# A change to a kernel

A Trainium2 kernel in raw Bass. Each change is traced through the code before it is run; then its result is given, and at the end why.

## The kernel

This version passes the check below. Parts that the changes do not touch are left out, as marked.

~~~python
import concourse.bass as bass
from concourse import mybir
from contextlib import ExitStack
P = 128
EPS = 1e-05
def macaron_kernel(nc, x, context, Wq, Wk, Wv, Wout, bout, gate_w, gate_b, expert_bias, w1, b1, w2, b2, out):
    fp32, f32r, i32, bf16 = (mybir.dt.float32, mybir.dt.float32r, mybir.dt.int32, mybir.dt.bfloat16)
    ALU = mybir.AluOpType
    ACT = mybir.ActivationFunctionType
    AX = mybir.AxisListType
    ds = bass.ds
    N = x.shape[0] * x.shape[1]
    D = x.shape[2]
    T = N // P
    KEYS = context.shape[0] * context.shape[1]
    KC = KEYS // P
    C = context.shape[2]
    H = Wq.shape[1] // D
    SCALE = float(D) ** -0.5
    SHARPEN = 1.5
    E, F = w1.shape[0], w1.shape[2]
    FC = F // P
    SLOTS = T + E - 1
    G = 4
    NG = T // G
    ROW = D + 3
    ID, SHIFT, RSTD = D, D + 1, D + 2
    x_rows = x.rearrange("b n d -> (b n) d").rearrange("(p t) d -> p t d", t=T)
    out_rows = out.rearrange("b n d -> (b n) d")
    x1 = nc.dram_tensor("x1", [N, D], fp32, kind="Internal").ap()
    REGION = T + 1
    EMPTY = SLOTS - T
    B1_EARLY = 3 * H * D // F
    slots = [nc.dram_tensor(f"slots{r}", [(E * REGION + EMPTY) * P, ROW], fp32, kind="Internal").ap()
             for r in range(2)]
    x1_rows = x1.rearrange("(p t) d -> p t d", t=T)
    ffn_dst = [x1, out_rows]
    ctx = ExitStack()
    with ctx:
        def sb(name, shape, dt, where=ctx):
            return where.enter_context(nc.sbuf_tensor(name, shape, dt))
        def sem(name):
            return ctx.enter_context(nc.semaphore(name))
        ROWS = sb("rows", [P, T, ROW], fp32)
        W1H = sb("w1_hi", [P, E, F], f32r)
        W1L = sb("w1_lo", [P, E, F], f32r)
        W2HL = sb("w2_hi_lo", [P, E, FC, 2, D], f32r)
        MH = sb("m_hi", [P, H, KEYS], f32r)
        ML = sb("m_lo", [P, H, KEYS], f32r)
        VWH = sb("vw_hi", [P, H, KC, D], f32r)
        VWL = sb("vw_lo", [P, H, KC, D], f32r)
        XN = sb("xn", [P, G, D], fp32)
        XNT = sb("xnT_or_oT", [P, G * P], fp32)
        X2 = [sb(f"x2_rows{k}", [P, G, ROW], fp32) for k in range(2)]
        IDN = sb("ident", [P, P], fp32)
        BEFORE = sb("before", [P, P], bf16)
        ONES = sb("ones", [P, P], bf16)
        FILL = sb("fill", [P, ROW], fp32)
        NHALF = sb("nhalf", [P, G], fp32)
        GWR = sb("gate_w", [E, D], fp32)
        GWT = sb("gate_wT", [P, E], fp32)
        GB = sb("gate_b", [P, E], fp32)
        EB = sb("expert_bias", [P, E], fp32)
        BO = sb("bout", [P, 1], fp32)
        PREF = sb("pref", [P, E], fp32)
        TIDX = sb("tile_index", [P, SLOTS], fp32)
        BN = [sb(f"bn{k}", [P, G, 6], fp32) for k in range(2)]
        MV = [sb(f"mean_var{k}", [P, G, 2], fp32) for k in range(2)]
        VE = [sb(f"var_eps{k}", [P, G], fp32) for k in range(2)]
        RS = [sb(f"rstd{k}", [P, G], fp32) for k in range(2)]
        SH = [sb(f"shift{k}", [P, G], fp32) for k in range(2)]
        LG = sb("logits", [P, G, E], fp32)
        MX = sb("row_max", [P, G], fp32)
        OH = [[sb(f"onehot{r}_{k}", [P, E, 1 + G], bf16) for k in range(2)] for r in range(2)]
        BASE = sb("region_base", [P, E, G], bf16)
        BASER = sb("region_row", [P, E], fp32)
        WRK = sb("route_work", [P, E, G], fp32)
        POSF = sb("pos_f", [P, G], fp32)
        POS = [sb(f"pos{k}", [P, G], i32) for k in range(2)]
        CNT = sb("counts", [P, 3, E], fp32)
        CNTI = sb("counts_int", [P, 2, E], i32)
        TAIL = sb("region_tail", [P, E], i32)
        ET = sb("expert_of_tile", [P, SLOTS], i32)
        TB = sb("block_of_tile", [P, SLOTS], i32)
        ETF = sb("tile_f", [P, SLOTS], fp32)
        SEL = sb("sel", [P, SLOTS, E], fp32)
        ONF = sb("ones_f", [P, 1], fp32)
        with ExitStack() as prep:
            WQR = sb("wq", [P, H, D], fp32, prep)
            WKR = sb("wk", [C, H, D], fp32, prep)
            WVR = sb("wv", [C, H, D], fp32, prep)
            WOR = sb("wout", [P, H, D], fp32, prep)
            CTX = sb("ctx", [P, KC, C], fp32, prep)
            CTXT = sb("ctxT", [C, KEYS], fp32, prep)
            WT = sb("wqT_wkT_wvT", [P, P + 2 * C], fp32, prep)
            WW = sb("wk_wqT_and_wv_wout", [C, 2, D], fp32, prep)
            MT = sb("m_tmp", [P, KEYS], fp32, prep)
            SM = sb("m_sum", [P, 2], fp32, prep)
            WRAW = sb("w_raw", [P, E, F], fp32, prep)
        with ExitStack() as ffn:
            B1 = sb("b1", [P, E, F], fp32, ffn)
            B2 = sb("b2", [P, E, D], fp32, ffn)
            NX = 6
            XS = sb("slot_rows", [P, NX, ROW], fp32, ffn)
            RES = sb("result_rows", [P, NX, D], fp32, ffn)
            IDS = sb("result_ids", [P, NX], i32, ffn)
            XSN = sb("slot_xn", [P, 2, D], fp32, ffn)
            XTH = sb("slot_xT_hi", [P, 2, P], f32r, ffn)
            XTL = sb("slot_xT_lo", [P, 2, P], f32r, ffn)
            HB = sb("h", [P, 3, F], fp32, ffn)
            HTH = sb("hT_hi", [P, 2, FC * P], f32r, ffn)
            HTL = sb("hT_lo", [P, 2, FC * P], f32r, ffn)
            XB = sb("x_b2", [P, NX, D], fp32, ffn)
            XB2 = sb("x_b2_y", [P, 2, D], fp32, ffn)
            YT = sb("y_lo_half", [P, 2, D], fp32, ffn)
        with ExitStack() as att:
            PTH = sb("probsT_hi", [P, 2, KC, G * P], f32r, att)
            PTL = sb("probsT_lo", [P, 2, KC, G * P], f32r, att)
            PR = sb("probs", [P, 4, KEYS], fp32, att)
            AXH = sb("xT_hi", [P, 2, G * P], f32r, att)
            AXL = sb("xT_lo", [P, 2, G * P], f32r, att)
            NM = sb("neg_max", [P, 4], fp32, att)
            SU = sb("row_sum", [P, 4], fp32, att)
            RI = sb("row_inv", [P, 4], fp32, att)
        BK = [ctx.enter_context(nc.psum_tensor(f"bank{i}", [P, 512], fp32)) for i in range(8)]
        x_in = [sem(f"x_in{k}") for k in range(3)]
        small_in = sem("small_in")
        w1_in = [sem(f"w1_in{k}") for k in range(2)]
        w2_in = [sem(f"w2_in{e}") for e in range(E)]
        attw_in = sem("attw_in")
        slots_filled = sem("slots_filled")
        memsets = sem("memsets")
        consts_ready = sem("consts_ready")
        fill_ready = sem("fill_ready")
        gate_ps, gate_ready = sem("gate_ps"), sem("gate_ready")
        w1_hi, w1_lo, w2_hi, w2_lo = sem("w1_hi"), sem("w1_lo"), sem("w2_hi"), sem("w2_lo")
        ctxT_ps, ctxT_ready = sem("ctxT_ps"), sem("ctxT_ready")
        wT_ps, wT_ready, ww_ps, ww_ready = sem("wT_ps"), sem("wT_ready"), sem("ww_ps"), sem("ww_ready")
        m_ps, vw_ps = sem("m_ps"), sem("vw_ps")
        m_tmp, m_shift, m_hi, m_lo = sem("m_tmp"), sem("m_shift"), sem("m_hi"), sem("m_lo")
        vw_hi, vw_lo = sem("vw_hi"), sem("vw_lo")
        pool_passed, dve_passed = sem("pool_passed"), sem("dve_passed")
        ln_bn, ln_agg, ln_ve, ln_rstd, ln_shift, ln_xn, ln_T = (
            [sem(f"{n}{k}") for k in range(2)] for n in ("ln_bn", "ln_agg", "ln_ve", "ln_rstd", "ln_shift", "ln_xn", "ln_T"))
        ln_keep = sem("ln_keep")
        raw_T, logit_ps = sem("raw_T"), sem("logit_ps")
        onehot_step, onehot_ready, sum_ready = sem("onehot_step"), sem("onehot_ready"), sem("sum_ready")
        rank_ps, ranked, pos_step, pos_ready = sem("rank_ps"), sem("ranked"), sem("pos_step"), sem("pos_ready")
        sorted_rows = [sem(f"sorted_rows{k}") for k in range(2)]
        total_ps = [sem(f"total_ps{r}") for r in range(2)]
        table_step = [sem(f"table_step{r}") for r in range(2)]
        tail_ready = [sem(f"tail_ready{r}") for r in range(2)]
        tail_filled = [sem(f"tail_filled{r}") for r in range(2)]
        routed = [sem(f"routed{r}") for r in range(2)]
        b1_in = [sem(f"b1_in{r}") for r in range(2)]
        b2_in = [sem(f"b2_in{r}") for r in range(2)]
        bias_half = [sem(f"bias_half{r}") for r in range(2)]
        slot_in = [[sem(f"slot_in{r}_{k}") for k in range(NX)] for r in range(2)]
        slot_out = [[sem(f"slot_out{r}_{k}") for k in range(NX)] for r in range(2)]
        s_xn, s_xT, s_xhi, s_xlo, s_h, s_hb, s_hT, s_hhi, s_hlo, s_y, s_xb, s_yb, s_fin, s_ids, s_x2 = (
            [sem(f"{n}{r}") for r in range(2)] for n in
            ("slot_xn_ready", "slot_xT_ps", "slot_xT_hi_ready", "slot_xT_lo_ready", "h_ps", "h_ready", "hT_ps",
             "hT_hi_ready", "hT_lo_ready", "y_ps", "y_hi_added", "y_lo_half", "slot_done", "ids_kept", "x_b2_ready"))
        x1_in = [sem("x1_first"), sem("x1_rest")]
        xT_hi, xT_lo = sem("xT_hi_ready"), sem("xT_lo_ready")
        scores, neg_max, probs, row_inv, normed = (sem("scores"), sem("neg_max_ready"), sem("probs_ready"),
                                                   sem("row_inv_ready"), sem("probs_normed"))
        pT_ps, pT_hi, pT_lo, av = sem("probsT_ps"), sem("probsT_hi_ready"), sem("probsT_lo_ready"), sem("av_done")
        o_kept, oT_ps, x2_ready = sem("o_kept"), sem("oT_ps"), sem("x2_ready")
        block = ctx.enter_context(nc.Block())
        HG = H * G
        BODY = 2 * HG
        UNITS = NG * HG
        LAG_HEAD, LAG_W2 = 0, 2
        LAG_T, LAG_AV = 3, 8
        def looped(it):
            return not isinstance(it, int)
        def rounds(eng, slot):
            for n in range(BODY + LAG_AV):
                slot(n, 0)
            with eng.Fori(1, NG // 2) as it:
                for n in range(LAG_AV, BODY + LAG_AV):
                    slot(n, it)
        def at_step(n, it, s, back=0):
            return [n // HG] if n % HG == s and (n // HG >= back or looped(it)) else []
        def group_tile(g, it):
            return (G * g + 2 * G * it) % T if looped(it) else G * g
        GATE, ATT = 0, 1
        RANKS, TOTALS = 0, 64
        RANK_BANK = [5, 7]
        def shifted(g, it, k=2):
            return g + k * it if looped(it) else g
        def tiles(eng, step, lags):
            full = (SLOTS - NX) // NX
            for m in range(2 * NX):
                step(m, 0)
            with eng.Fori(1, full) as it:
                for m in range(NX, 2 * NX):
                    step(m, it)
            for m in range(NX * (full + 1), SLOTS + lags):
                step(m, 0)
        def later(j, k, it):
            return j >= k or looped(it)
        def live(m, lag):
            return 0 <= m - lag < SLOTS
        registers = [0]
        def register_of(eng, at, top):
            registers[0] += 1
            reg = eng.alloc_register(f"loaded{registers[0]}")
            eng.reg_load(reg, at)
            return eng.snap(reg, donate=True, min_val=0, max_val=top)
        def expert(eng, j, it):
            return register_of(eng, ET[0:1, ds(j + NX * it, 1)] if looped(it) else ET[0:1, j:j + 1], E - 1)
        def fill_tails(eng, r, experts_):
            eng.wait_ge(tail_ready[r], 1)
            for e in experts_:
                row = register_of(eng, TAIL[0:1, e:e + 1], E * REGION * P - P)
                eng.dma_start(slots[r][ds(row, P), :], FILL[:, :]).then_inc(tail_filled[r], 16)
        def apart(eng, passed):
            eng.sem_inc(passed, 1)
        @block.sync
        def _(sp):
            def load_x(t0, t1, k):
                sp.dma_start(ROWS[:, t0:t1, 0:D], x_rows[:, t0:t1, :]).then_inc(x_in[k], 16)
            load_x(0, G, 0)
            load_x(G, 2 * G, 1)
            sp.dma_start(CTX[:, :, :], context.rearrange("b m c -> (b m) c").rearrange("(k p) c -> p k c", p=P))\
                .then_inc(attw_in, 16)
            sp.dma_start(WKR[:, :, :], Wk.rearrange("c (h q) -> c h q", h=H)).then_inc(attw_in, 16)
            sp.dma_start(WVR[:, :, :], Wv.rearrange("c (h q) -> c h q", h=H)).then_inc(attw_in, 16)
            sp.dma_start(WQR[:, :, :], Wq.rearrange("d (h q) -> d h q", h=H)).then_inc(attw_in, 16)
            sp.dma_start(WOR[:, :, :], Wout.rearrange("(h p) q -> p h q", h=H)).then_inc(attw_in, 16)
            sp.dma_start(WRAW[:, 0, :], w1[0]).then_inc(w1_in[0], 16)
            load_x(2 * G, T, 2)
            sp.dma_start(WRAW[:, 1:E, :], w1[1:E].rearrange("e d f -> d e f")).then_inc(w1_in[1], 16)
            sp.wait_ge(fill_ready, 1)
            for r in range(2):
                sp.dma_start(slots[r][E * REGION * P:, :].rearrange("(j p) w -> p j w", p=P),
                             FILL[:, :].unsqueeze(1).to_broadcast([P, EMPTY, ROW])).then_inc(slots_filled, 16)
            for e in range(E):
                if e == E - 1:
                    sp.wait_ge(wT_ps, H)
                    sp.dma_start(B1[:, 0:B1_EARLY, :], b1[0:B1_EARLY].partition_broadcast(P)).then_inc(b1_in[0], 16)
                sp.wait_ge(w1_lo, e + 1)
                sp.dma_start(WRAW[:, e, :].rearrange("p (c d) -> p c d", c=FC),
                             w2[e].rearrange("(c p) d -> p c d", p=P)).then_inc(w2_in[e], 16)
            def experts(r):
                if r == 0:
                    sp.wait_ge(ww_ps, H)
                else:
                    sp.wait_ge(pT_hi, UNITS + LAG_AV - LAG_T)
                    sp.wait_ge(pT_lo, UNITS + LAG_AV - LAG_T - 1)
                    sp.wait_ge(av, UNITS)
                if r == 0:
                    fill_tails(sp, r, range(0, E, 2))
                sp.dma_start(B2[:, :, :], b2.partition_broadcast(P)).then_inc(b2_in[r], 16)
                first = B1_EARLY if r == 0 else 0
                sp.dma_start(B1[:, first:E, :], b1[first:E].partition_broadcast(P)).then_inc(b1_in[r], 16)
                if r == 1:
                    fill_tails(sp, r, range(0, E, 2))
                if r == 0:
                    sp.wait_ge(w2_lo, E)
                sp.wait_ge(slots_filled, 32)
                sp.wait_ge(routed[r], 1)
                sp.wait_ge(tail_filled[r], 16 * E)
                for k in range(2):
                    sp.wait_ge(sorted_rows[k], 16 * T // 2 * (r + 1))
                slot_tiles = slots[r].rearrange("(j p) w -> p j w", p=P)
                def load(m, it):
                    if not live(m, 0):
                        return
                    at = TB[0:1, ds(m + NX * it, 1)] if looped(it) else TB[0:1, m:m + 1]
                    block_ = register_of(sp, at, E * REGION + EMPTY - 1)
                    if later(m, NX, it):
                        sp.wait_ge(s_x2[r], m - NX + 1 + NX * it)
                        sp.wait_ge(s_ids[r], m - NX + 1 + NX * it)
                    sp.dma_start(XS[:, m % NX:m % NX + 1, :], slot_tiles[:, ds(block_, 1), :])\
                        .then_inc(slot_in[r][m % NX], 16)
                tiles(sp, load, 0)
            experts(0)
            for k in range(NX):
                sp.wait_ge(slot_out[0][k], 16 * ((SLOTS - 1 - k) // NX + 1))
            sp.dma_start(ROWS[:, 0:G, 0:D], x1_rows[:, 0:G, :]).then_inc(x1_in[0], 16)
            sp.dma_start(ROWS[:, G:T, 0:D], x1_rows[:, G:T, :]).then_inc(x1_in[1], 16)
            experts(1)
            for k in range(NX):
                sp.wait_ge(slot_out[1][k], 16 * ((SLOTS - 1 - k) // NX + 1))
        @block.gpsimd
        def _(pool):
            pool.memset(IDN[:, :], 0.0).then_inc(memsets, 1)
            pool.memset(BEFORE[:, :], 0.0).then_inc(memsets, 1)
            pool.memset(FILL[:, :], 0.0).then_inc(memsets, 1)
            pool.memset(ONES[:, :], 1.0)
            pool.memset(NHALF[:, :], -0.5).then_inc(memsets, 1)
            pool.memset(ONF[:, :], 1.0)
            for r in range(2):
                pool.memset(OH[r][0][:, :, 0:1], 0.0)
            pool.wait_ge(memsets, 4)
            pool.affine_select(out=IDN[:, :], in_=IDN[:, :], compare_op=ALU.not_equal, fill=1.0, base=0,
                               pattern=[[-1, P]], channel_multiplier=1)
            pool.affine_select(out=BEFORE[:, :], in_=BEFORE[:, :], compare_op=ALU.is_ge, fill=1.0, base=0,
                               pattern=[[-1, P]], channel_multiplier=1)
            pool.iota(PREF[:, :], pattern=[[-1, E]], base=E, channel_multiplier=0,
                      allow_small_or_imprecise_dtypes=True)
            pool.iota(BASE[:, :, :], pattern=[[REGION, E], [0, G]], base=0, channel_multiplier=0,
                      allow_small_or_imprecise_dtypes=True)
            pool.iota(BASER[:, :], pattern=[[REGION * P, E]], base=0, channel_multiplier=0,
                      allow_small_or_imprecise_dtypes=True)
            pool.iota(TIDX[:, :], pattern=[[1, SLOTS]], base=0, channel_multiplier=0,
                      allow_small_or_imprecise_dtypes=True).then_inc(consts_ready, 1)
            pool.iota(FILL[:, ID:ID + 1].bitcast(i32), pattern=[[0, 1]], base=N, channel_multiplier=0)\
                .then_inc(fill_ready, 1)
            pool.iota(ROWS[:, :, ID].bitcast(i32), pattern=[[1, T]], base=0, channel_multiplier=T)\
                .then_inc(consts_ready, 1)
            def rstd(kind, job):
                pool.wait_ge(ln_ve[kind], job + 1)
                pool.tensor_tensor(RS[kind][:, :], VE[kind][:, :], NHALF[:, :], ALU.pow).then_inc(ln_rstd[kind], 1)
            def sort_tile(r, job, k, i, rows):
                if i == 0:
                    pool.wait_ge(pos_ready, job + 1)
                    pool.wait_ge(ln_keep, job + 1)
                    apart(pool, pool_passed)
                pool.indirect_dma_start(slots[r][:, :], bass.IndirectOffsetOnAxis(ap=POS[k][:, i:i + 1], axis=0),
                                        rows, None).then_inc(sorted_rows[k], 16)
            rstd(GATE, 0)
            rstd(GATE, 1)
            for g in range(NG):
                if g + 2 < NG:
                    rstd(GATE, g + 2)
                for i in range(G):
                    sort_tile(0, g, g % 2, i, ROWS[:, G * g + i, :])
            def experts(r):
                def step(m, it):
                    if live(m, 5):
                        j = m - 5
                        pool.wait_ge(s_xb[r], j + 1 + NX * it)
                        pool.wait_ge(s_ids[r], j + 1 + NX * it)
                        if later(j, NX, it):
                            pool.wait_ge(slot_out[r][j % NX], 16 * (j // NX) + 16 * it)
                        pool.tensor_tensor(RES[:, j % NX, :], XB2[:, j % 2, :], YT[:, j % 2, :], ALU.add)\
                            .then_inc(s_fin[r], 1)
                        pool.wait_ge(s_fin[r], j + 1 + NX * it)
                        apart(pool, pool_passed)
                        pool.indirect_dma_start(
                            ffn_dst[r], bass.IndirectOffsetOnAxis(ap=IDS[:, j % NX:j % NX + 1], axis=0),
                            RES[:, j % NX, :], None, bounds_check=N - 1, oob_is_err=False)\
                            .then_inc(slot_out[r][j % NX], 16)
                tiles(pool, step, 5)
            experts(0)
            rstd(ATT, 0)
            def slot(n, it):
                if n:
                    u = n - 1
                    pool.wait_ge(row_inv, u + 1 + BODY * it)
                    apart(pool, pool_passed)
                    pool.tensor_scalar(PR[:, u % 4, :], PR[:, u % 4, :], RI[:, u % 4:u % 4 + 1], 1.0,
                                       ALU.mult, ALU.mult).then_inc(normed, 1)
                for g in at_step(n, it, 12):
                    rstd(ATT, shifted(g + 1, it))
                for i in range(G):
                    for g in at_step(n, it, 14 + 2 * i, 2):
                        sort_tile(1, shifted(NG + g - 2, it), g % 2, i, X2[g % 2][:, i, :])
                for g in at_step(n, it, 28, 1):
                    rstd(GATE, shifted(NG + g - 1, it))
            rounds(pool, slot)
            rstd(GATE, 2 * NG - 1)
            for i in range(G):
                sort_tile(1, 2 * NG - 2, 0, i, X2[0][:, i, :])
            for i in range(G):
                sort_tile(1, 2 * NG - 1, 1, i, X2[1][:, i, :])
            experts(1)
        @block.scalar
        def _(act):
            act.dma_start(GWR[:, :], gate_w).then_inc(small_in, 16)
            act.dma_start(GB[:, :], gate_b.partition_broadcast(P)).then_inc(small_in, 16)
            act.dma_start(EB[:, :], expert_bias.partition_broadcast(P)).then_inc(small_in, 16)
            act.dma_start(BO[:, :], bout.rearrange("(d a) -> d a", a=1)).then_inc(small_in, 16)
            def norm(kind, job, rows, tiles_):
                act.wait_ge(ln_shift[kind], job + 1)
                if kind == ATT:
                    act.wait_ge(ln_T[GATE], job + NG - 2 if looped(job) or job >= 2 else NG)
                elif looped(job) or job >= NG:
                    act.wait_ge(ln_T[ATT], job - NG + 3 if looped(job) or job < 2 * NG - 1 else NG + 1)
                elif job:
                    act.wait_ge(ln_T[GATE], job)
                for i in tiles_:
                    last = act.activation(XN[:, i, :], rows(i), ACT.Identity, bias=SH[kind][:, i:i + 1],
                                          scale=RS[kind][:, i:i + 1])
                if i == G - 1:
                    last.then_inc(ln_xn[kind], 1)
            def rows_at(t0):
                return lambda i: (ROWS[:, t0 + i, 0:D] if isinstance(t0, int) else
                                  ROWS[:, ds(t0 + i, 1), 0:D].rearrange("p a d -> p (a d)"))
            def x2_at(k):
                return lambda i: X2[k][:, i, 0:D]
            def raw_evac(job, bank):
                act.wait_ge(ln_T[GATE], job + 1)
                if isinstance(job, int) and job < NG:
                    if job:
                        act.wait_ge(logit_ps, job)
                else:
                    act.wait_ge(oT_ps, job - NG + 1)
                act.activation(XNT[:, :], BK[bank][:, :], ACT.Copy).then_inc(raw_T, 1)
            def wT_evac(h):
                act.wait_ge(wT_ps, h + 1)
                if h:
                    act.wait_ge(ww_ps, h)
                act.activation(WT[:, :], BK[0][:, 0:P + 2 * C], ACT.Copy).then_inc(wT_ready, 1)
            def ww_evac(h):
                act.wait_ge(ww_ps, h + 1)
                if h:
                    act.wait_ge(m_ps, h)
                    act.wait_ge(vw_ps, h)
                act.activation(WW[:, :, :].rearrange("c s d -> c (s d)"), BK[1][0:C, 0:2 * D], ACT.Copy)\
                    .then_inc(ww_ready, 1)
            def products(h):
                act.wait_ge(m_ps, h + 1)
                if h:
                    act.wait_ge(m_lo, h)
                act.activation(MT[:, :], BK[3][:, :], ACT.Copy, scale=SHARPEN * SCALE, accum_out=SM[:, 0:1])\
                    .then_inc(m_tmp, 1)
                act.wait_ge(vw_ps, h + 1)
                act.activation(VWH[:, h, :, :].rearrange("p c d -> p (c d)"), BK[4][:, :], ACT.Copy)\
                    .then_inc(vw_hi, 1)
            def w2_high(e):
                act.wait_ge(w2_in[e], 16)
                act.activation(W2HL[:, e, :, 0, :], WRAW[:, e, :].rearrange("p (c d) -> p c d", c=FC), ACT.Copy)\
                    .then_inc(w2_hi, 1)
            act.wait_ge(x_in[0], 16)
            norm(GATE, 0, rows_at(0), range(G))
            raw_evac(0, 6)
            act.wait_ge(ctxT_ps, 1)
            act.activation(CTXT[:, :], BK[5][0:C, :], ACT.Copy).then_inc(ctxT_ready, 1)
            wT_evac(0)
            ww_evac(0)
            wT_evac(1)
            for s in range(NG + max(LAG_HEAD, LAG_W2)):
                h = s - LAG_HEAD
                if s + 1 < NG:
                    act.wait_ge(x_in[min(s + 1, 2)], 16)
                    norm(GATE, s + 1, rows_at(G * (s + 1)), range(G))
                if s == NG:
                    fill_tails(act, 0, range(1, E, 2))
                if 0 <= h < H:
                    products(h)
                if 0 <= h < H - 1:
                    ww_evac(h + 1)
                if s + 1 < NG:
                    raw_evac(s + 1, 6)
                if 0 <= h < H - 2:
                    wT_evac(h + 2)
                if s < E:
                    act.wait_ge(w1_in[min(s, 1)], 16)
                    act.activation(W1H[:, s, :], WRAW[:, s, :], ACT.Copy).then_inc(w1_hi, 1)
                if 0 <= s - LAG_W2 < E:
                    w2_high(s - LAG_W2)
            def experts(r):
                def slot_norm(m, it):
                    act.wait_ge(slot_in[r][m % NX], 16 * (m // NX + 1) + 16 * it)
                    if later(m, 2, it):
                        act.wait_ge(s_xT[r], m - 1 + NX * it)
                    act.activation(XSN[:, m % 2, :], XS[:, m % NX, 0:D], ACT.Identity,
                                   bias=XS[:, m % NX, SHIFT:SHIFT + 1], scale=XS[:, m % NX, RSTD:RSTD + 1])\
                        .then_inc(s_xn[r], 1)
                def step(m, it):
                    if live(m, 5):
                        j = m - 5
                        act.wait_ge(s_y[r], j + 1 + NX * it)
                        if later(j, 2, it):
                            act.wait_ge(s_fin[r], j - 1 + NX * it)
                        act.activation(YT[:, j % 2, :], BK[6 + j % 2][:, D:2 * D], ACT.Copy, scale=0.5)\
                            .then_inc(s_yb[r], 1)
                    if live(m, 3):
                        j = m - 3
                        act.wait_ge(s_hT[r], j + 1 + NX * it)
                        if later(j, 2, it):
                            act.wait_ge(s_y[r], j - 1 + NX * it)
                        act.activation(HTH[:, j % 2, :], BK[4 + j % 2][:, :], ACT.Relu).then_inc(s_hhi[r], 1)
                    if live(m, 0):
                        act.wait_ge(s_xT[r], m + 1 + NX * it)
                        if later(m, 2, it):
                            act.wait_ge(s_h[r], m - 1 + NX * it)
                        act.activation(XTH[:, m % 2, :], BK[m % 2][:, 0:P], ACT.Copy).then_inc(s_xhi[r], 1)
                    if live(m, -1):
                        slot_norm(m + 1, it)
                if r == 1:
                    fill_tails(act, r, range(1, E, 2))
                slot_norm(0, 0)
                tiles(act, step, 5)
            experts(0)
            act.wait_ge(x1_in[0], 16)
            norm(ATT, 0, rows_at(0), range(G))
            def xT_evac(g, it):
                act.wait_ge(ln_T[ATT], shifted(g, it) + 1)
                act.activation(AXH[:, g % 2, :], BK[6][:, :], ACT.Copy).then_inc(xT_hi, 1)
            xT_evac(0, 0)
            def slot(n, it):
                act.wait_ge(neg_max, n + 1 + BODY * it)
                if n >= 4:
                    act.wait_ge(pT_ps, n - 3 + BODY * it)
                act.activation(PR[:, n % 4, :], BK[n % 2][:, :], ACT.Exp, bias=NM[:, n % 4:n % 4 + 1],
                               accum_out=SU[:, n % 4:n % 4 + 1]).then_inc(probs, 1)
                if n >= LAG_T:
                    u = n - LAG_T
                    act.wait_ge(pT_ps, u + 1 + BODY * it)
                    if u % G == 0 and (u // G >= 2 or looped(it)):
                        act.wait_ge(av, G * (u // G) - G + BODY * it)
                    act.activation(PTH[:, (u // G) % 2, :, (u % G) * P:(u % G + 1) * P],
                                   BK[2 + u % 2][:, :].rearrange("p (c q) -> p c q", c=KC), ACT.Copy)\
                        .then_inc(pT_hi, 1)
                for i in range(G):
                    for g in at_step(n, it, 14 + i):
                        norm(ATT, shifted(g + 1, it), rows_at(group_tile(g + 1, it)), [i])
                for g in at_step(n, it, 20):
                    xT_evac(g + 1, it)
                for g in at_step(n, it, 8, 1):
                    o_evac(g - 1, it)
                for i in range(2):
                    for g in at_step(n, it, 30 + i, 1):
                        norm(GATE, shifted(NG + g - 1, it), x2_at((g - 1) % 2), [i])
                    for g in at_step(n, it, i, 2):
                        norm(GATE, shifted(NG + g - 2, it), x2_at(g % 2), [2 + i])
                for g in at_step(n, it, 3, 2):
                    raw_evac(shifted(NG + g - 2, it), 7)
            def o_evac(g, it):
                act.wait_ge(av, HG * (g + 1) + BODY * it)
                act.wait_ge(logit_ps, NG + g + 2 * it)
                act.activation(XNT[:, :], BK[4 + g % 2][:, :], ACT.Identity, bias=BO[:, 0:1]).then_inc(o_kept, 1)
            rounds(act, slot)
            o_evac(NG - 1, 0)
            norm(GATE, 2 * NG - 1, x2_at(1), range(G))
            raw_evac(2 * NG - 1, 7)
            experts(1)
        @block.vector
        def _(dve):
            v = nc.vector
            def row_of(t):
                return ROWS[:, t, 0:D] if isinstance(t, int) else ROWS[:, ds(t, 1), 0:D].rearrange("p a d -> p (a d)")
            def rows_at(t0):
                return lambda i: row_of(t0 + i)
            def x2_at(k):
                return lambda i: X2[k][:, i, 0:D]
            def stats(kind, job, rows, tiles_):
                if looped(job):
                    apart(dve, dve_passed)
                for i in tiles_:
                    last = v.bn_stats(BN[kind][:, i, :], rows(i))
                if i == G - 1:
                    last.then_inc(ln_bn[kind], 1)
            def moments(kind, job):
                dve.wait_ge(ln_bn[kind], job + 1)
                if looped(job) or job:
                    dve.wait_ge(ln_xn[kind], job)
                apart(dve, dve_passed)
                for i in range(G):
                    last = v.bn_aggr(MV[kind][:, i, :], BN[kind][:, i, :])
                last.then_inc(ln_agg[kind], 1)
                dve.wait_ge(ln_agg[kind], job + 1)
                v.tensor_scalar(VE[kind][:, :], MV[kind][:, :, 1], EPS, None, ALU.add).then_inc(ln_ve[kind], 1)
            def shift(kind, job, span=None, t0=None):
                dve.wait_ge(ln_rstd[kind], job + 1)
                v.scalar_tensor_tensor(out=SH[kind][:, :], in0=MV[kind][:, :, 0], scalar=-1.0, in1=RS[kind][:, :],
                                       op0=ALU.mult, op1=ALU.mult).then_inc(ln_shift[kind], 1)
                if kind == GATE:
                    dve.wait_ge(ln_shift[kind], job + 1)
                    v.tensor_copy(span[:, :, SHIFT:SHIFT + 1], SH[kind][:, :].unsqueeze(2))
                    if t0 is not None:
                        ids = ROWS[:, t0:t0 + G, ID:ID + 1] if isinstance(t0, int) else ROWS[:, ds(t0, G), ID:ID + 1]
                        v.tensor_copy(span[:, :, ID:ID + 1].bitcast(i32), ids.bitcast(i32))
                    v.tensor_copy(span[:, :, RSTD:RSTD + 1], RS[kind][:, :].unsqueeze(2)).then_inc(ln_keep, 1)
            CHAIN = 6
            def onehot(r, job, k, steps):
                bias = lambda b: b[:, :].unsqueeze(1).to_broadcast([P, G, E])
                over = lambda: MX[:, :].unsqueeze(2).to_broadcast([P, G, E])
                lg = LG[:, :, :]
                mine = OH[r][k]
                for i in steps:
                    if i == 0:
                        dve.wait_ge(logit_ps, job + 1)
                    elif i < 7:
                        dve.wait_ge(onehot_step, CHAIN * job + i)
                    if i == 0:
                        v.tensor_tensor(lg, BK[7][:, 0:G * E].rearrange("p (t e) -> p t e", e=E), bias(GB), ALU.add)\
                            .then_inc(onehot_step, 1)
                    elif i == 1:
                        v.tensor_tensor(lg, lg, bias(EB), ALU.add).then_inc(onehot_step, 1)
                    elif i == 2:
                        v.tensor_reduce(MX[:, :], lg, AX.X, ALU.max).then_inc(onehot_step, 1)
                    elif i == 3:
# ... lines 590 to 619 left out
                def link(ins):
                    step[0] += 1
                    ins.then_inc(table_step[r], 1)
                    dve.wait_ge(table_step[r], step[0])
# ... lines 624 to 640 left out
            def experts(r):
                dve.wait_ge(b2_in[r], 16)
                v.tensor_scalar(B2[:, :, :], B2[:, :, :], 0.5, None, ALU.mult).then_inc(bias_half[r], 1)
                dve.wait_ge(bias_half[r], 1)
                def step(m, it):
                    if m == 2:
                        dve.wait_ge(b1_in[r], 16 * (2 - r))
                    if live(m, 2):
# ... lines 649 to 655 left out
                        if later(j, NX, it):
                            dve.wait_ge(s_xb[r], j - NX + 1 + NX * it)
                        v.tensor_tensor(XB[:, j % NX, :].unsqueeze(1), XS[:, j % NX, 0:D].unsqueeze(1),
                                        B2[:, ds(e, 1), :], ALU.add).then_inc(s_x2[r], 1)
                    if live(m, 3):
                        j = m - 3
# ... lines 662 to 669 left out
                    if live(m, 2):
                        j = m - 2
                        dve.wait_ge(slot_in[r][j % NX], 16 * (j // NX + 1) + 16 * it)
                        if later(j, NX, it):
                            dve.wait_ge(slot_out[r][j % NX], 16 * (j // NX) + 16 * it)
                        v.tensor_copy(IDS[:, j % NX:j % NX + 1], XS[:, j % NX, ID:ID + 1].bitcast(i32))\
                            .then_inc(s_ids[r], 1)
                    if live(m, 5):
# ... lines 678 to 683 left out
            def w1_low(e):
                dve.wait_ge(w1_hi, e + 1)
                v.tensor_tensor(W1L[:, e, :], WRAW[:, e, :], W1H[:, e, :].bitcast(fp32), ALU.subtract)\
                    .then_inc(w1_lo, 1)
            def w2_low(e):
                dve.wait_ge(w2_hi, e + 1)
                v.tensor_tensor(W2HL[:, e, :, 1, :], WRAW[:, e, :].rearrange("p (c d) -> p c d", c=FC),
                                W2HL[:, e, :, 0, :].bitcast(fp32), ALU.subtract).then_inc(w2_lo, 1)
            def head(h):
                dve.wait_ge(m_tmp, h + 1)
# ... lines 694 to 704 left out
            def ln_start(g):
                dve.wait_ge(x_in[min(g, 2)], 16)
                stats(GATE, g, rows_at(G * g), range(G))
                moments(GATE, g)
            def ln_end(g):
                shift(GATE, g, ROWS[:, G * g:G * g + G, :])
# ... lines 711 to 721 left out
            ln_end(2)
            for s in range(NG + max(LAG_HEAD, LAG_W2)):
                if 0 < s < NG:
                    for i in range(8):
                        onehot(0, s, s % 2, [i])
                        if s + 2 < NG and i < G:
                            stats(GATE, s + 2, rows_at(G * (s + 2)), [i])
                        elif s + 2 < NG and i == 6:
                            moments(GATE, s + 2)
                if s == NG:
                    table(0)
                if 0 <= s - LAG_HEAD < H:
                    head(s - LAG_HEAD)
                if 0 < s < NG:
                    positions(0, s, s % 2, s // 2, range(3))
                    if s + 2 < NG:
                        ln_end(s + 2)
                if s < E:
                    w1_low(s)
                if 0 <= s - LAG_W2 < E:
                    w2_low(s - LAG_W2)
            experts(0)
            def xT_low(g, it, cols):
                dve.wait_ge(xT_hi, g + 1 + 2 * it)
                last = v.tensor_tensor(AXL[:, g % 2, cols], BK[6][:, cols], AXH[:, g % 2, cols].bitcast(fp32),
                                       ALU.subtract)
                if cols.stop == G * P:
                    last.then_inc(xT_lo, 1)
# ... lines 750 to 754 left out
            def new_rows(g, it, i):
                dve.wait_ge(oT_ps, g + 1 + 2 * it)
                dve.wait_ge(sorted_rows[g % 2], 16 * G * ((NG + g) // 2 + it))
                v.tensor_tensor(X2[g % 2][:, i, 0:D], row_of(group_tile(g, it) + i), BK[7][:, i * D:(i + 1) * D],
                                ALU.add).then_inc(x2_ready, 1)
            def slot(n, it):
# ... lines 761 to 773 left out
                for i in range(G):
                    for g in at_step(n, it, 7 + i):
                        if n == 7 and not looped(it):
                            dve.wait_ge(x1_in[1], 16)
                        stats(ATT, shifted(g + 1, it), rows_at(group_tile(g + 1, it)), [i])
# ... lines 779 to 815 left out
        def _(pe):
            def xn_transposes(kind, job, bank):
                pe.wait_ge(ln_xn[kind], job + 1)
                for i in range(G):
                    last = pe.transpose(BK[bank][:, i * P:(i + 1) * P], XN[:, i, :], IDN[:, :])
                last.then_inc(ln_T[kind], 1)
            def gate_logits(job):
                pe.wait_ge(raw_T, job + 1)
                for i in range(G):
                    last = pe.matmul(BK[7][:, i * E:(i + 1) * E], XNT[:, i * P:(i + 1) * P], GWT[:, :],
                                     start=True, stop=True)
                last.then_inc(logit_ps, 1)
            def ranks(r, job, k):
                pe.wait_ge(onehot_ready, job + 1)
                if looped(job) or job:
                    pe.wait_ge(sum_ready, job)
                    pe.wait_ge(ranked, job)
                out = BK[RANK_BANK[r]][:, RANKS:RANKS + E * G].rearrange("p (e t) -> p e t", e=E)
                mine = OH[r][k]
                pe.matmul(out, ONES[:, :], BASE[:, :, :], start=True, stop=False)
                for i in range(G):
                    pe.matmul(out[:, :, i:G], ONES[:, :], mine[:, :, i:i + 1].to_broadcast([P, E, G - i]),
                              start=False, stop=False)
                pe.matmul(out, BEFORE[:, :], mine[:, :, 1:1 + G], start=False, stop=True).then_inc(rank_ps, 1)
            def totals(r):
                pe.wait_ge(sum_ready, NG * (r + 1))
                pe.wait_ge(ranked, NG * (r + 1))
                pe.matmul(BK[RANK_BANK[r]][:, TOTALS:TOTALS + E], ONES[:, :], OH[r][0][:, :, 0], start=True, stop=True)\
                    .then_inc(total_ps[r], 1)
            def three(out, wh, wl, mh, ml, start, stop):
                pe.matmul(out, wh, mh, start=start, stop=False)
                pe.matmul(out, wh, ml, start=False, stop=False)
                return pe.matmul(out, wl, mh, start=False, stop=stop)
            def experts(r):
                def step(m, it):
                    if m == 4 and r == 0:
                        pe.wait_ge(w2_lo, E)
                    if live(m, 3):
                        j = m - 3
# ... lines 855 to 877 left out
                    if live(m, 0):
                        pe.wait_ge(s_xn[r], m + 1 + NX * it)
                        if later(m, 2, it):
                            pe.wait_ge(s_xlo[r], m - 1 + NX * it)
                        pe.transpose(BK[m % 2][:, 0:P], XSN[:, m % 2, :], IDN[:, :]).then_inc(s_xT[r], 1)
                    if live(m, 1):
                        j = m - 1
# ... lines 885 to 901 left out
            def head_transposes(h):
                if h:
                    pe.wait_ge(wT_ready, h)
                pe.transpose(BK[0][:, 0:P], WQR[:, h, :], IDN[:, :])
                pe.transpose(BK[0][:, P:P + C], WKR[:, h, :], IDN[0:C, 0:C])
                pe.transpose(BK[0][:, P + C:P + 2 * C], WVR[:, h, :], IDN[0:C, 0:C]).then_inc(wT_ps, 1)
            def head_weights(h):
                pe.wait_ge(wT_ready, h + 1)
                if h:
                    pe.wait_ge(ww_ready, h)
                pe.matmul(BK[1][0:C, 0:D], WT[:, P:P + C], WT[:, 0:P], start=True, stop=True)
                pe.matmul(BK[1][0:C, D:2 * D], WT[:, P + C:P + 2 * C], WOR[:, h, :], start=True, stop=True)\
                    .then_inc(ww_ps, 1)
            def head_products(h):
                pe.wait_ge(ww_ready, h + 1)
                if h:
                    pe.wait_ge(m_tmp, h)
                pe.matmul(BK[3][:, :], WW[:, 0, :], CTXT[:, :], start=True, stop=True).then_inc(m_ps, 1)
                if h:
                    pe.wait_ge(vw_lo, h)
                for c in range(KC):
                    last = pe.matmul(BK[4][:, c * D:(c + 1) * D], CTXT[:, c * P:(c + 1) * P], WW[:, 1, :],
                                     start=True, stop=True)
                last.then_inc(vw_ps, 1)
            head_transposes(0)
            head_weights(0)
            ranks(0, 0, 0)
            head_transposes(1)
            for s in range(NG + LAG_HEAD):
                h = s - LAG_HEAD
                if 0 <= h:
                    head_products(h)
# ... lines 934 to 953 left out
            def slot(n, it):
# ... lines 955 to 965 left out
                if n >= LAG_AV:
# ... lines 967 to 969 left out
                    if c == 0:
                        pe.wait_ge(pT_lo, G * hh + G + BODY * it)
                        if h == 0 and (g >= 2 or looped(it)):
                            pe.wait_ge(o_kept, g - 1 + 2 * it)
                    three(BK[4 + g % 2][:, :], VWH[:, h, c, :], VWL[:, h, c, :], PTH[:, hh % 2, c, :],
                          PTL[:, hh % 2, c, :], h == 0 and c == 0, h == H - 1 and c == KC - 1).then_inc(av, 1)
                if n >= LAG_T:
                    u = n - LAG_T
# ... lines 978 to 995 left out
            def o_transposes(g, it):
                pe.wait_ge(o_kept, g + 1 + 2 * it)
                pe.wait_ge(onehot_ready, NG + g + 2 * it)
                pe.wait_ge(ranked, NG + g + 2 * it)
                for i in range(G):
                    last = pe.transpose(BK[7][:, i * D:(i + 1) * D], XNT[:, i * P:(i + 1) * P], IDN[:, :])
                last.then_inc(oT_ps, 1)
# ... lines 1003 to 1011 left out
_INS = ["L0_attn_x", "L0_attn_context", "L0_attn_Wq", "L0_attn_Wk", "L0_attn_Wv", "L0_attn_Wout", "L0_attn_bout",
        "L0_ffn_gate_w", "L0_ffn_gate_b", "L0_ffn_expert_bias", "L0_ffn_w1", "L0_ffn_b1", "L0_ffn_w2", "L0_ffn_b2"]
def kernel(**inputs):
# ... lines 1015 to 1020 left out
    for name in _INS:
        a = _np.ascontiguousarray(inputs[name])
        arrays[f"in_{name}"] = a
        args.append(nc.dram_tensor(f"in_{name}", a.shape, _mybir.dt.from_np(a.dtype), kind="ExternalInput").ap())
    shape = tuple(inputs["L0_attn_x"].shape)
    out = nc.dram_tensor("out_0", shape, _mybir.dt.float32, kind="ExternalOutput").ap()
# ... lines 1027 to 1030 left out
~~~

## The check

Each version is built for the chip and then run in the instruction-level simulator with its race detector on. The run must end, and the outputs must be finite and agree with the reference within bounds. A version can fail by a data race, a semaphore race, a deadlock, NaN or inf, wrong values, a read of memory that it has not written, or a refusal by the build. The simulator fills memory that was never written with NaN and refuses most reads of bytes that still belong to an earlier tile. The race detector takes semaphore waits and drains, with what follows from them, as order. Queue order serves between TensorE's matmuls and transposes, except in the row-tile case below; on another engine it does not order a compute instruction's write after an earlier compute instruction's read, whatever the distance. It also counts as data races, when nothing orders them, two engines on one PSUM bank and 32-partition quadrant, reads included; two matmuls from different row tiles of one tiling mode into one bank and quadrant; and two Pool instructions in which different Q7 cores both read or both write the same 16 partitions, the cores being counted from each operand's start partition. A wait on an engine's compute instruction covers its earlier compute instructions. Most reads of SBUF or PSUM bytes last written under another tensor's name are refused, padding included.

## Change 1, to the kernel above

~~~diff
--- before.py
+++ after.py
@@ -101,10 +101,8 @@
             B1 = sb("b1", [P, E, F], fp32, ffn)
             B2 = sb("b2", [P, E, D], fp32, ffn)
             NX = 6
-            XS = sb("slot_rows", [P, NX, ROW], fp32, ffn)
             RES = sb("result_rows", [P, NX, D], fp32, ffn)
             IDS = sb("result_ids", [P, NX], i32, ffn)
-            XSN = sb("slot_xn", [P, 2, D], fp32, ffn)
             XTH = sb("slot_xT_hi", [P, 2, P], f32r, ffn)
             XTL = sb("slot_xT_lo", [P, 2, P], f32r, ffn)
             HB = sb("h", [P, 3, F], fp32, ffn)
@@ -113,6 +111,8 @@
             XB = sb("x_b2", [P, NX, D], fp32, ffn)
             XB2 = sb("x_b2_y", [P, 2, D], fp32, ffn)
             YT = sb("y_lo_half", [P, 2, D], fp32, ffn)
+            XS = sb("slot_rows", [P, NX, ROW], fp32, ffn)
+            XSN = sb("slot_xn", [P, 2, D], fp32, ffn)
         with ExitStack() as att:
             PTH = sb("probsT_hi", [P, 2, KC, G * P], f32r, att)
             PTL = sb("probsT_lo", [P, 2, KC, G * P], f32r, att)
@@ -171,7 +171,7 @@
         HG = H * G
         BODY = 2 * HG
         UNITS = NG * HG
-        LAG_HEAD, LAG_W2 = 0, 2
+        LAG_HEAD, LAG_W2 = 2, 3
         LAG_T, LAG_AV = 3, 8
         def looped(it):
             return not isinstance(it, int)
@@ -253,13 +253,13 @@
                     sp.wait_ge(av, UNITS)
                 if r == 0:
                     fill_tails(sp, r, range(0, E, 2))
-                sp.dma_start(B2[:, :, :], b2.partition_broadcast(P)).then_inc(b2_in[r], 16)
                 first = B1_EARLY if r == 0 else 0
                 sp.dma_start(B1[:, first:E, :], b1[first:E].partition_broadcast(P)).then_inc(b1_in[r], 16)
+                if r == 0:
+                    sp.wait_ge(vw_ps, H)
+                sp.dma_start(B2[:, :, :], b2.partition_broadcast(P)).then_inc(b2_in[r], 16)
                 if r == 1:
                     fill_tails(sp, r, range(0, E, 2))
-                if r == 0:
-                    sp.wait_ge(w2_lo, E)
                 sp.wait_ge(slots_filled, 32)
                 sp.wait_ge(routed[r], 1)
                 sp.wait_ge(tail_filled[r], 16 * E)
@@ -477,6 +477,8 @@
                             act.wait_ge(s_y[r], j - 1 + NX * it)
                         act.activation(HTH[:, j % 2, :], BK[4 + j % 2][:, :], ACT.Relu).then_inc(s_hhi[r], 1)
                     if live(m, 0):
+                        if m == 0 and r == 0:
+                            act.wait_ge(w2_lo, E)
                         act.wait_ge(s_xT[r], m + 1 + NX * it)
                         if later(m, 2, it):
                             act.wait_ge(s_h[r], m - 1 + NX * it)
~~~

### Trace

1. Hunks, in order.
 - XS and XSN move to the end of the ffn group. Each tensor after them shifts down; the group total is unchanged.
 - `LAG_HEAD, LAG_W2 = 2, 3` shifts head work by two steps and w2 splitting by one (banks 0, 1, 3, 4; WT, WW, MT, WRAW).
 - SP: the B1 remainder precedes B2. B2 gains `sp.wait_ge(vw_ps, H)`, and `w2_lo` is removed.
 - ACT: `act.wait_ge(w2_lo, E)` at m == 0, r == 0.

2. Shapes. KEYS, F = 512 and D = 128 fit the banks. H, NG and E are not printed as numbers; `at_step(n, it, 30 + i, 1)` and PE's `if 0 <= h: head_products(h)` suggest H = NG = 8, and E = 8 is taken.
 - prep, in bytes per partition: WQR, WKR, WVR and WOR end at 16384. CTX, CTXT, WT, WW, MT, SM follow, then WRAW (16384 long), ending near 39944 for C = 64 or 41480 for C = 128.
 - new ffn, roughly, gaps between tensors not counted: B1 0–16384, B2 –20480, RES –23552, IDS –23576, XTH –24600, XTL –25624, HB –31768, HTH –35864, HTL –39960, XB –43032, XB2 –44056, YT –45080, XS –48224, XSN –49248.

3. Does the slot load need `w2_lo`? XS starts near 45080, past WRAW for either C. XSN is past it too, so `slot_norm(0, 0)` before the new ACT wait touches no prep bytes.

4. Who first overwrites WRAW in round 0? XTH on ACT or, by C, XTL behind it; XTH comes after `act.wait_ge(w2_lo, E)`. That wait covers DVE's w2_low(7) and its earlier head work on MT and SM; w2_low waited for `w2_hi`, so ACT's own reads are covered. XTL follows `s_xhi`. RES needs `s_xb`. IDS is written at m = 2; XTL's and HB's lines are unseen, but PE needs `s_xlo` from DVE for tile 0, and that value can only follow XTH.

5. Can PE meet head banks early, without SP's wait? The m = 0 transpose writes BK[0], whose last ACT reader signals `wT_ready`, awaited by head_weights(7). Tile 1's transpose needs `slot_norm(1)`, behind the ACT wait; banks 2–5 come after XTH. No conflict.

6. B2 over CTX, CTXT and, for C = 64, WT: head_products(7) reads CTXT last, and `vw_ps` reaches 8 there. B1's remainder covers only WOR, whose reads end at `ww_ps` 8. Both are ordered.

7. Does the longer lag wedge the head loop?
 - s = 0, 1: ACT and DVE skip head work through `0 <=`.
 - s = 2: products(0), ww_evac(1), wT_evac(2).
 - s = 7: h = 5; wT_evac(7) lets SP pass `wT_ps` = 8 and load w2[7].
 - s = 10: w2_high(7) and w2_low(7), inside range(11).
 - s = 8: ACT first does `fill_tails(act, 0, ...)`, needing table(0), which DVE runs before head(6). Does totals(0) on PE wait for head_products(7)? That product needs `m_tmp` 7, which ACT gives after fill_tails, so totals after the whole loop would close a cycle. Its call site is left out, as is any guard on negative h there. The printed lines do not establish the cycle.

8. Round 1 puts XS and XSN over att bytes: AXL 45056–49152, then NM, SU, RI to about 49200. SP waits `av` ≥ UNITS before its loads. The rounds run to n = 71 at it = 3, including surplus scores of group 8. Is AXL free? AV work at n = 71 is the 256th unit and follows PE's earlier instructions. The scores lines are unseen, but `neg_max` consumption on ACT requires those scores.

9. XSN[:, 1] covers NM, which ACT's last Exp reads; ACT queue order does not protect that. ACT later does `raw_evac(2 * NG - 1, 7)`, whose `raw_T` leads through logits, `pos_ready` and `sorted_rows` to SP's load and `slot_in`, which ACT awaits. Pool's last RI reads precede `rstd(GATE, 2 * NG - 1)`, whose `ln_rstd` DVE awaits on that chain. Closed.

10. B2 in round 1 meets surplus PTL writes. Units 256–259 use half 0 and SP waits `pT_lo` 260; unit 260 lies in half 1 from 24576, past B2's end. RES, XTH and HB follow the step 9 chain.

11. Round 0 to attention: AXL, AXH and NM now fall on XS, XSN, XB, XB2, YT. SP waits every `slot_out[0]`, then loads x1; ACT waits `x1_in[0]`, and DVE's AXL write waits `xT_hi`. Pool's last scatter followed DVE's last `s_xb`, so the XS and XSN reads are done.

12. Weighing: no fault stands in the printed lines. The riskiest new access is XTH over WRAW, closed by `act.wait_ge(w2_lo, E)`. The remaining doubt is a deadlock through the unseen totals(0). The added `vw_ps` wait fits totals running before the last products, since tail_ready would otherwise have covered them. A pass is forecast.

Verdict before the run: it passes the check (chance of passing: 75 in 100).

### Result

The version passed the check.

## Why change 1 passed

A near version failed with a data race:

~~~text
RaceCondition: Single-core race (core 0)
WRITE(b2) without proper synchronization with prior op READ(ctxT) which is PE instruction #194, but this WRITE is only synchronized with PE instructions through #193. The current op is SDMA packets on HWDGE queue of SP (qSPDynamicHW) engines 0,1,2,3,4,5,6,7,8,9,10,11,12,13,14,15 (#25 on engine 0).
Prior Instruction I-7247 :  PE Matmult wait:S[m_tmp]>=7 out=[dt.float32@bank3_set:[[512, 128], [1, 512]]] in=[dt.float32@ctxT_set:[[512, 96], [1, 512]], dt.float32@wk_wqT_and_wv_wout_set:[[256, 96], [1, 128]]] start_tensor_calc=True stop_tensor_calc=True tile_size=(128, 128) tile_position=(0, 0)  update:S[m_ps]++1
[cut]
~~~

From that version to this one:

~~~diff
--- before.py
+++ after.py
@@ -102,8 +102,6 @@
             B2 = sb("b2", [P, E, D], fp32, ffn)
             NX = 6
-            XS = sb("slot_rows", [P, NX, ROW], fp32, ffn)
             RES = sb("result_rows", [P, NX, D], fp32, ffn)
             IDS = sb("result_ids", [P, NX], i32, ffn)
-            XSN = sb("slot_xn", [P, 2, D], fp32, ffn)
             XTH = sb("slot_xT_hi", [P, 2, P], f32r, ffn)
             XTL = sb("slot_xT_lo", [P, 2, P], f32r, ffn)
@@ -114,4 +112,6 @@
             XB2 = sb("x_b2_y", [P, 2, D], fp32, ffn)
             YT = sb("y_lo_half", [P, 2, D], fp32, ffn)
+            XS = sb("slot_rows", [P, NX, ROW], fp32, ffn)
+            XSN = sb("slot_xn", [P, 2, D], fp32, ffn)
         with ExitStack() as att:
             PTH = sb("probsT_hi", [P, 2, KC, G * P], f32r, att)
@@ -254,11 +254,11 @@
                 if r == 0:
                     fill_tails(sp, r, range(0, E, 2))
-                sp.dma_start(B2[:, :, :], b2.partition_broadcast(P)).then_inc(b2_in[r], 16)
                 first = B1_EARLY if r == 0 else 0
                 sp.dma_start(B1[:, first:E, :], b1[first:E].partition_broadcast(P)).then_inc(b1_in[r], 16)
+                if r == 0:
+                    sp.wait_ge(vw_ps, H)
+                sp.dma_start(B2[:, :, :], b2.partition_broadcast(P)).then_inc(b2_in[r], 16)
                 if r == 1:
                     fill_tails(sp, r, range(0, E, 2))
-                if r == 0:
-                    sp.wait_ge(w2_lo, E)
                 sp.wait_ge(slots_filled, 32)
                 sp.wait_ge(routed[r], 1)
@@ -478,4 +478,6 @@
                         act.activation(HTH[:, j % 2, :], BK[4 + j % 2][:, :], ACT.Relu).then_inc(s_hhi[r], 1)
                     if live(m, 0):
+                        if m == 0 and r == 0:
+                            act.wait_ge(w2_lo, E)
                         act.wait_ge(s_xT[r], m + 1 + NX * it)
                         if later(m, 2, it):
~~~

The place most easily broken is the round-0 load of `B2`. Counting `CTXT` as 96 partitions from the message, C = 96: `CTX` takes bytes 16384–17920, `CTXT` 17920–19968 and `WT` starts at 19968, while `B2` takes 16384–20480.

In the kernel before the change, `LAG_HEAD` was 0. `fill_tails` waits on `tail_ready`, raised in left-out lines, by all signs `table(0)`, and DVE runs that only after `head(7)`, which waits `m_tmp` 8. `m_tmp` 8 follows `m_ps` 8, so `tail_ready` covered the read of `CTXT` that the message names; whether `head(7)` also waits for the later matmuls behind `vw_ps` 8 stands in left-out lines. With `LAG_HEAD` = 2, `table(0)` at s = 8 precedes `head(6)`, and that cover is gone. `ww_ps` 8 is raised by `head_weights(7)`, before `head_products(7)`.

The near version's message names this pair: WRITE(b2) on SP's queue against READ(ctxT) by the matmul waiting `S[m_tmp]>=7`, with order only through #193. The passing version issues `B2` after `sp.wait_ge(vw_ps, H)`, and `vw_ps` 8 is raised by the last matmul that reads `CTXT`. `B1`'s remainder may go first: `B1_EARLY` = 6 leaves bytes 12288–16384, `WOR`, last read under `ww_ps` 8.

The rule, from the check and the message, is that a DMA write counts as ordered after PE's read only by a semaphore wait or a drain, or by what follows from them.

On a chip. No chip run of this version is shown, and a pass in the simulator leaves that open.

The trace in hindsight. Step 6 decided it: `B2` over `CTXT`, closed by `vw_ps` 8. Step 12 also saw that `tail_ready` no longer covers the last products.

Step 7 is false in "wT_evac(7) lets SP pass `wT_ps` = 8": PE's `head_transposes(7)` raises that count, and `wT_evac(7)` only waits for it. The finding does not depend on this.

The pass settles the deadlock doubt of steps 7 and 12: the left-out `totals(0)` call closes no cycle. Steps 4, 7 and 8 rested partly on left-out lines; step 2 inferred H, NG and E.

To carry over. When a loop lag delays the last readers of a buffer past a signal that used to come after them, recheck each DMA that reuses those bytes, and require order after the last reader, for example by a wait on its own semaphore.
